# A change to a kernel

A Trainium2 kernel in raw Bass. Each change is traced through the code before it is run; then its result is given, and at the end why.

## The inputs

From the reference program:

~~~python
kernel_name = 'mk_xattn_ffn_d2_seqx_r8_838e70'
~~~

The reference program's inputs, by name, type and shape:

~~~text
x: float32 [128, 64, 128]
ctx_1024: float32 [128, 64, 128]
L0_xattn_igate_w: float32 [8, 384]
L0_xattn_igate_b: float32 [8]
L0_xattn_fgate_w: float32 [8, 384]
L0_xattn_fgate_b: float32 [8]
L0_xattn_ln_scale: float32 [128]
L0_ffn_router_w: float32 [8, 128]
L0_ffn_experts_bias: float32 [8]
L0_ffn_w1: float32 [8, 128, 256]
L0_ffn_w3: float32 [8, 128, 256]
L0_ffn_w2: float32 [8, 256, 128]
L0_ffn_sw1: float32 [1, 128, 256]
L0_ffn_sw3: float32 [1, 128, 256]
L0_ffn_sw2: float32 [1, 256, 128]
L1_xattn_Wq: float32 [128, 128]
L1_xattn_bq: float32 [128]
L1_xattn_Wk: float32 [128, 128]
L1_xattn_bk: float32 [128]
L1_xattn_Wv: float32 [128, 128]
L1_xattn_bv: float32 [128]
L1_xattn_Wp: float32 [128, 128]
L1_xattn_bp: float32 [128]
L1_ffn_w1: float32 [8, 128, 352]
L1_ffn_w3: float32 [8, 128, 352]
L1_ffn_w2: float32 [8, 352, 128]
~~~

## The kernel

This version passes the check below. Parts that the changes do not touch are left out, as marked.

~~~python
from contextlib import ExitStack
import numpy as np
import concourse.bass as bass
from concourse import mybir
F32 = mybir.dt.float32
BF16 = mybir.dt.bfloat16
F16 = mybir.dt.float16
U32 = mybir.dt.uint32
ACT = mybir.ActivationFunctionType
ALU = mybir.AluOpType
AX = mybir.AxisListType
B, S, D = 128, 64, 128
TOKENS = B * S
P = 128
TILES = 4
GROUP = TILES * P
GB = GROUP // S
GROUPS = TOKENS // GROUP
PAIRS = B // 2
LN_EPS = 1e-5
H0 = 8
DH0 = D // H0
HP0 = H0 // 2
VW0 = DH0 + 1
CELL_EPS = 1e-6
NSPLIT = 3
MASKED = -1.0e30
A_ROW = S
M_ROW = A_ROW + NSPLIT * 2 * HP0
DECAY_ROWS = M_ROW + NSPLIT * 2
DECAY_PAD = 96
# ... lines 32 to 42 left out
ONE = 1
SLOT_TILES = 2 * TOKENS // GROUP + E0 - 1
REGION = TOKENS + GROUP
# ... lines 46 to 49 left out
class Steps:
    def __init__(self, eng, sem):
        self.eng, self.sem, self.base, self.n = eng, sem, 0, 0
    def at(self, base):
        self.base, self.n = base, 0
    def __call__(self, ins):
        self.n += 1
        ins.then_inc(self.sem, 1)
        self.eng.wait_ge(self.sem, ONE + self.base + self.n)
class Semaphores:
    def __init__(self):
        self.rooms, self.named = {}, {}
    def clear(self, sp, phase):
        for sem in self.named[phase]:
            sp.sem_clear(sem)
    def free(self, phase):
        self.rooms.pop(phase).close()
class Room:
    def __init__(self, nc, ctx, sems, phase):
        self.nc, self.ctx, self.phase, self.all_sems, self.from_zero = nc, ctx, phase, [], []
        self.sems = sems.rooms.setdefault(phase, ExitStack())
        sems.named[phase] = self.all_sems
    def sb(self, name, shape, dt=F32):
        return self.ctx.enter_context(self.nc.sbuf_tensor(f"{self.phase}_{name}", shape, dt))
    def ps(self, name, shape):
        return self.ctx.enter_context(self.nc.psum_tensor(f"{self.phase}_{name}", shape, F32))
    def sem(self, name):
        self.all_sems.append(self.sems.enter_context(self.nc.semaphore(f"{self.phase}_{name}")))
        return self.all_sems[-1]
    def pool_dma_sem(self, name):
        sem = self.sem(name)
        self.from_zero.append(sem)
        return sem
    def start_at_one(self, sp):
        for sem in self.all_sems:
            if sem not in self.from_zero:
                sp.sem_inc(sem, ONE)
    def sem2(self, name):
        return [self.sem(f"{name}{k}") for k in range(2)]
def apart(eng):
    eng.nop(nofuse=True)
def by_unit(weights):
    return weights[:, :].rearrange("p (e h) -> p e h", e=UNITS0)
class SplitWeights:
    def __init__(self, nc, ctx, sems):
        r = self.room = Room(nc, ctx, sems, "split")
        N = UNITS0 * HID0
        self.names = ("w1", "w3", "w2")
        self.table = r.sb("table", [P, UNITS0, 6, HID0], F16)
        self.hi, self.lo = ([self.table[:, :, 2 * w + part, :] for w in range(3)] for part in range(2))
        self.tops, self.top = r.sb("tops", [P, 3]), r.sb("top", [P, 2])
        self.one, self.scales = r.sb("one", [1, 2]), r.sb("scales", [1, 4])
        self.ones, self.all, self.square = r.sb("ones", [1, P]), r.sb("all", [P, 4]), r.sb("square", [P, 1])
        self.unscale, self.to_hidden, self.y_unscale = (r.sb(n, [P, 1]) for n in ("unscale", "to_hidden", "y_unscale"))
        self.half, self.minus_half = r.sb("half", [P, 1]), r.sb("minus_half", [P, 1])
        self.ident = r.sb("ident", [P, P])
        self.loaded, self.step = r.sem("loaded"), r.sem("step")
        self.fed = r.sem("fed")
    def hold_raw(self, ctx):
        N = UNITS0 * HID0
        self.raw = [ctx.enter_context(self.room.nc.sbuf_tensor(f"split_{n}_raw", [P, N], F32)) for n in self.names]
    def load(self, sp, a):
        sp.dma_start(self.ident[:, :], a["ident"]).then_inc(self.loaded, 16)
        for w, name in enumerate(self.names):
            sp.dma_start(self.raw[w][:, :], a[name].rearrange("d e f -> d (e f)")).then_inc(self.loaded, 16)
    def largest(self, v):
        v.memset(self.ones[:, :], 1.0).then_inc(self.step, 1)
        v.wait_ge(self.loaded, ONE + 16 * 4)
        for w in range(3):
            v.tensor_reduce(self.tops[:, w:w + 1], self.raw[w][:, :], AX.X, ALU.max, apply_absolute_value=True).then_inc(self.step, 1)
# ... lines 120 to 126 stand in the diff
        step(v.tensor_reduce(self.one[:, :], ps[0:1, 0:2 * P].rearrange("o (n p) -> o n p", n=2), AX.X, ALU.max))
        step(v.tensor_scalar(self.scales[:, 2:4], self.one[:, :], TINY, 1.0 / W_TOP, ALU.max, ALU.mult))
        step(v.reciprocal(self.scales[:, 0:2], self.scales[:, 2:4]))
        v.wait_ge(self.fed, ONE + 2)
        step(v.tensor_copy(self.all[:, :], ps[:, 0:4]))
        bound = (D * W_TOP) ** 2 / H_TOP
        v.tensor_scalar(self.unscale[:, :], self.all[:, 2:3], 1.0 / X_SCALE, None, ALU.mult)
        v.tensor_scalar(self.to_hidden[:, :], self.all[:, 0:1], 1.0 / (X_SCALE * bound), None, ALU.mult)
        step(v.tensor_tensor(self.square[:, :], self.all[:, 2:3], self.all[:, 2:3], ALU.mult))
        step(v.scalar_tensor_tensor(out=self.y_unscale[:, :], in0=self.square[:, :], scalar=bound, in1=self.all[:, 3:4],
# ... lines 137 to 147 stand in the diff
            ins = pe.matmul(ps[0:1, n * P:(n + 1) * P], self.top[:, n:n + 1], self.ident[:, :], start=True, stop=True)
        ins.then_inc(self.fed, 1)
# ... lines 150 to 159 stand in the diff
class HeadBuffers:
    def __init__(self, nc, ctx, sems):
        r = self.room = Room(nc, ctx, sems, "heads")
        self.vheads = [r.sb(f"vheads{k}", [P, GB, HP1, 2, VW1]) for k in range(3)]
    def clear(self, v, blank):
        for k in range(3):
            v.memset(self.vheads[k][:, :, :, :, :], 0.0).then_inc(blank, 1)
        v.wait_ge(blank, ONE + 3)
        for k in range(3):
            for n in range(2):
                v.memset(self.vheads[k][n * S:(n + 1) * S, :, :, n, DH1:VW1], 1.0).then_inc(blank, 1)
class LayerNorm:
    def __init__(self, r):
        self.sums = [r.sb(f"sums{k}", [P, TILES, 6]) for k in range(2)]
        self.mv = [r.sb(f"mv{k}", [P, TILES, 2]) for k in range(2)]
        self.rstd = [r.sb(f"rstd{k}", [P, TILES]) for k in range(2)]
        self.shifted = [r.sb(f"shifted{k}", [P, TILES]) for k in range(2)]
        self.power = r.sb("power", [P, TILES])
        self.shifted_done, self.sums_done = r.sem("shifted_done"), r.sem("sums_done")
        self.var_done, self.rstd_done = r.sem("var_done"), r.sem("rstd_done")
# ... lines 180 to 196 left out
    def root(self, pool, n, k):
# ... lines 198 to 200 left out
        pool.tensor_scalar(self.shifted[k][:, :], self.mv[k][:, :, 1], LN_EPS, None, ALU.add).then_inc(self.shifted_done, 1)
# ... lines 202 to 212 left out
def over_groups(eng, step, n=GROUPS):
# ... lines 214 to 222 left out
def over_fours(eng, step, n=GROUPS):
# ... lines 224 to 226 left out
            step(j, q, False, 3)
        step(j + 1, 0, False, 3)
    for q in range(1, 4):
        step(n // 4 - 1, q, False, 3 - q)
def whole(t):
    return t[(slice(None),) * len(t.shape)]
def tiles_of(dram, g):
    return dram[bass.ds(g * GROUP, GROUP), :].rearrange("(t p) d -> p t d", p=P)
class Early:
    def __init__(self, nc, ctx):
# ... lines 237 to 243 stand in the diff
        wq, wk, wv, wkv = (r.sb(n, [D, 2 * H0]) for n in ("wq", "wk", "wv", "wkv"))
        bias = r.sb("bias", [2 * H0, 1])
        xn = [r.sb(f"xn{k}", [P, TILES, D]) for k in range(2)]
        rows = [r.sb(f"rows{k}", [2 * H0, GROUP]) for k in range(2)]
        ln = LayerNorm(r)
        psT = [r.ps(f"psT{k}", [P, GROUP]) for k in range(2)]
        psG = [r.ps(f"psG{k}", [P, GROUP]) for k in range(2)]
        const_in = r.sem("const_in")
        x_in, ctx_in = [r.sem(f"x_in{g}") for g in range(GROUPS)], [r.sem(f"ctx_in{g}") for g in range(GROUPS)]
# ... lines 253 to 258 stand in the diff
        def group(g):
# ... lines 260 to 278 stand in the diff
            for g in range(GROUPS):
                ln.root(pool, g, g % 2)
        @block.vector
        def _(v):
            def statistics(g):
                v.wait_ge(x_in[g], ONE + 16)
                ln.statistics(v, g, g % 2, res.x[:, group(g), :])
            def normalise(g):
                if g >= 2:
                    v.wait_ge(turned, ONE + g - 1)
                ln.apply(v, g, g % 2, res.x[:, group(g), :], xn[g % 2]).then_inc(xn_done, 1)
            statistics(0)
            v.wait_ge(const_in, ONE + 16 * len(consts))
            v.tensor_tensor(wkv[:, :], wk[:, :], wv[:, :], ALU.add).then_inc(const_in, 1)
            for g in range(GROUPS):
                if g + 1 < GROUPS:
# ... lines 295 to 300 stand in the diff
                pe.wait_ge(xn_done, ONE + g + 1)
                if g >= 2:
                    pe.wait_ge(xnT_done, ONE + g - 1)
                for t in range(TILES):
                    ins = pe.transpose(psT[g % 2][:, t * P:(t + 1) * P], xn[g % 2][:, t, :], ident[:, :])
                ins.then_inc(turned, 1)
            pe.wait_ge(const_in, ONE + 16 * len(consts) + 1)
            turn(0)
            for g in range(GROUPS):
                pe.wait_ge(ctx_in[g], ONE + 16)
                if g >= 2:
                    pe.wait_ge(rows_done, ONE + g - 1)
                pe.matmul(psG[g % 2][0:2 * H0, :], wkv[:, :], early.ctxT[:, tokens(g)], start=True, stop=False)
                if g + 1 < GROUPS:
# ... lines 315 to 320 stand in the diff
                act.wait_ge(turned, ONE + g + 1)
                act.activation(early.xnT[:, tokens(g)], psT[g % 2][:, :], ACT.Copy).then_inc(xnT_done, 1)
            act.wait_ge(const_in, ONE + 16 * len(consts))
            xnT_out(0)
            for g in range(GROUPS):
                if g + 1 < GROUPS:
                    xnT_out(g + 1)
                if g >= 2:
                    act.wait_ge(rows_stored[g % 2], ONE + 16 * (g // 2))
                act.wait_ge(summed, ONE + g + 1)
                act.activation(rows[g % 2][:, :], psG[g % 2][0:2 * H0, :], ACT.Identity, bias=bias[:, 0:1]).then_inc(rows_done, 1)
# ... lines 332 to 437 stand in the diff
        h, ln, ln_scale, h_done, y_done = cell.h, cell.ln, cell.ln_scale, cell.h_done, cell.y_done
# ... lines 439 to 447 stand in the diff
        def tokens(g):
            return slice(g * GROUP, (g + 1) * GROUP)
        def group(g):
# ... lines 451 to 491 stand in the diff
            cell.power_const(pool)
            for g in range(GROUPS):
                if g + 1 < GROUPS:
                    cell.begin(pool, g)
                    if g:
                        cell.finish(pool, g - 1)
                if g >= 5 and g % 2:
                    cell.next_root(pool, (g - 5) // 2, g - 5, g - 3)
        @block.tensor
        def _(pe):
            def scores(g, i):
                c, n_ = i % 2, TILES * g + i
                if n_ >= 2:
                    pe.wait_ge(decay_done, ONE + n_ - 1)
                pe.matmul(psA[c][:, :], dk[g % 2][:, i * P:(i + 1) * P], dq[g % 2][:, i, :], start=True, stop=True).then_inc(arg_done, 1)
                if n_ >= 2:
                    pe.wait_ge(cT_done, ONE + n_ - 1)
# ... lines 509 to 512 left out
                ins.then_inc(qk_done, 1)
            def values(g, i):
                c, n_ = i % 2, TILES * g + i
                pe.wait_ge(cT_done, ONE + n_ + 1)
                if i == 0:
                    pe.wait_ge(vals_in[g % 2], ONE + 16 * (g // 2 + 1))
                if g >= 2:
                    pe.wait_ge(h_done, ONE + g - 1)
                for m in range(HP0):
                    for b2 in range(2):
                        at, col = (i % 2) * H0 * VW0 + 2 * m * VW0, (b2 * HP0 + m) * S
                        ins = pe.matmul(psV[g % 2][i // 2][b2 * S:(b2 + 1) * S, at:at + 2 * VW0], cT[c][:, col:col + S],
                                        vals[g % 2][:, (2 * i + b2) * HP0 + m, :, :].rearrange("p n w -> p (n w)"), start=True, stop=True)
                ins.then_inc(values_done, 1)
            for g in range(GROUPS):
                pe.wait_ge(a_in[g % 2], ONE + 16 * (g // 2 + 1))
                pe.wait_ge(m_in[g % 2], ONE + 16 * (g // 2 + 1))
                pe.wait_ge(queries_done, ONE + g + 1)
                pe.wait_ge(keys_in[g % 2], ONE + 16 * (g // 2 + 1))
                scores(g, 0)
                if g:
                    values(g - 1, TILES - 1)
                scores(g, 1)
                for i in range(2, TILES):
                    values(g, i - 2)
                    scores(g, i)
                values(g, TILES - 2)
            values(GROUPS - 1, TILES - 1)
        @block.scalar
        def _(act):
# ... lines 543 to 561 stand in the diff
                if more:
                    spread_queries(g + 1, (0, 1))
                decays(g, 1)
                if g >= 2:
                    cell.apply(act, g - 2)
                decays(g, 2)
                if more:
                    spread_queries(g + 1, (2, 3))
                decays(g, 3)
            cell.apply(act, GROUPS - 2)
        @block.vector
        def _(v):
            steps = Steps(v, norm_step)
            def weigh(g, i):
                c, n_ = i % 2, TILES * g + i
                v.wait_ge(qk_done, ONE + n_ + 1)
                v.wait_ge(decay_done, ONE + n_ + 1)
                if n_ >= 2:
                    v.wait_ge(values_done, ONE + n_ - 1)
                v.scalar_tensor_tensor(out=cT[c][:, :], in0=psS[c][:, :], scalar=float(DH0) ** -0.5,
                                       in1=decay[c][:, :], op0=ALU.mult, op1=ALU.mult).then_inc(cT_done, 1)
            def divide(g):
                k = g % 2
                v.wait_ge(values_done, ONE + TILES * (g + 1))
# ... lines 586 to 619 left out
class Cell:
    def __init__(self, nc, ctx, sems, res):
        r = self.room = Room(nc, ctx, sems, "cell")
        self.res = res
        self.ln_scale = r.sb("ln_scale", [P, D])
        self.h, self.y = [r.sb(f"h{k}", [P, TILES, D]) for k in range(2)], [r.sb(f"y{k}", [P, TILES, D]) for k in range(2)]
        self.ln = LayerNorm(r)
        self.minus, self.start = [r.sb(f"minus{k}", [P, TILES]) for k in range(2)], [r.sb(f"start{k}", [P, TILES]) for k in range(2)]
        self.h_done, self.minus_done, self.start_done = r.sem("h"), r.sem("minus"), r.sem("start")
        self.y_done, self.ys_done, self.tail_done = r.sem("y"), r.sem("ys"), r.sem("tail")
        self.next_sums, self.next_step = r.sb("next_sums", [P, TILES, 6]), r.sem("next_step")
        self.shifted, self.power, self.rstd = (r.sb(f"next_{n}", [P, GROUPS * TILES]) for n in ("shifted", "power", "rstd"))
        self.root_step, self.rstd_done = r.sem("root_step"), r.sem("next_rstd")
        self.xn = [r.sb(f"xn{k}", [P, TILES, D]) for k in range(2)]
    def begin(self, pool, g):
# ... lines 635 to 638 left out
        pool.tensor_scalar(self.minus[k][:, :], self.ln.mv[k][:, :, 0], -1.0, None, ALU.mult).then_inc(self.minus_done, 1)
        pool.wait_ge(self.minus_done, ONE + g + 1)
        pool.wait_ge(self.ln.rstd_done, ONE + g + 1)
        pool.tensor_tensor(self.start[k][:, :], self.minus[k][:, :], self.ln.rstd[k][:, :], ALU.mult).then_inc(self.start_done, 1)
    def apply(self, act, g):
# ... lines 644 to 648 left out
        for t in range(TILES):
            ins = act.activation(self.y[k][:, t, :], self.h[k][:, t, :], ACT.Identity, bias=self.start[k][:, t:t + 1],
                                 scale=self.ln.rstd[k][:, t:t + 1])
# ... lines 652 to 684 left out
class MoeInputs:
    def __init__(self, nc, ctx, sems, a, split):
        r = self.room = Room(nc, ctx, sems, "moe_in")
        self.ident = split.ident
        self.router, self.bias, self.iota = r.sb("router", [D, E0]), r.sb("bias", [P, E0]), r.sb("iota", [P, E0])
        self.earlier, self.every = r.sb("earlier", [P, P], BF16), r.sb("every", [P, P], BF16)
        self.region, self.region8 = r.sb("region", [P, TILES * E0]), r.sb("region8", [P, E0])
        self.steps512 = r.sb("steps512", [P, GROUPS])
        self.order, self.ones8 = r.sb("order", [P, SLOT_TILES]), r.sb("ones8", [P, E0])
        self.loaded = r.sem("loaded")
        self.consts = ((self.router, a["router"]), (self.bias, a["router_b"]), (self.iota, a["iota"]),
                       (self.earlier, a["earlier"].bitcast(BF16)), (self.every, a["every"].bitcast(BF16)),
                       (self.region, a["region"]), (self.region8, a["region8"]), (self.steps512, a["steps512"]),
                       (self.order, a["order"]), (self.ones8, a["ones8"]))
    def load(self, sp):
        for dst, src in self.consts:
            sp.dma_start(whole(dst), src).then_inc(self.loaded, 16)
class Routing:
    def __init__(self, nc, ctx):
        self.x = ctx.enter_context(nc.sbuf_tensor("res_x", [P, GROUPS * TILES, D], F32))
        self.row = ctx.enter_context(nc.sbuf_tensor("res_row", [P, GROUPS * TILES, 2], U32))
        self.slot = ctx.enter_context(nc.sbuf_tensor("res_slot", [P, GROUPS * TILES, 2], U32))
        self.cw = ctx.enter_context(nc.sbuf_tensor("res_cw", [P, GROUPS * TILES, 2], F32))
        self.mv = ctx.enter_context(nc.sbuf_tensor("res_mv", [P, GROUPS * TILES, 2], F32))
def phase_moe(nc, sems, a, s, sw, res, front, given, raw, cell):
    T4 = TILES * E0
    UNITS = GROUPS + SLOT_TILES
    NB, NW, AHEAD = 6, 4, 4
    with ExitStack() as ctx:
        r = Room(nc, ctx, sems, "moe")
        ident, router, bias, iota, earlier, every = front.ident, front.router, front.bias, front.iota, front.earlier, front.every
        region, region8, steps512, order, ones8 = front.region, front.region8, front.steps512, front.order, front.ones8
        xn = cell.xn + [r.sb(f"xn{k}", [P, TILES, D]) for k in range(2, 4)]
        xnT = [r.sb(f"xnT{k}", [D, GROUP]) for k in range(2)]
# ... lines 719 to 724 left out
        either = [r.sb(f"either{k}", [P, TILES, E0], BF16) for k in range(2)]
# ... lines 726 to 734 left out
        rows, owners = r.sb("rows", [P, SLOT_TILES], U32), r.sb("owners", [P, SLOT_TILES], U32)
# ... lines 736 to 752 left out
        xn_done, turned, x_hi_done, x_lo_done = r.sem("xn"), r.sem("turned"), r.sem("x_hi"), r.sem("x_lo")
# ... lines 754 to 756 left out
        hi_done, lo_done, y_done, added = r.sem2("hi"), r.sem2("lo"), r.sem("y"), r.sem("added")
# ... lines 758 to 761 left out
        block = ctx.enter_context(nc.Block())
# ... lines 763 to 765 left out
        def _(sp):
# ... lines 767 to 779 left out
            def load(j):
                b, u = j % NB, GROUPS + j
                row = sp.value_load(rows[0:1, j:j + 1], min_val=0, max_val=E0 * REGION)
                if j >= NB:
                    sp.wait_ge(turned, ONE + u - NB + 1)
                sp.dma_start(xs[b][:, :, :], s["xs"][bass.ds(row, GROUP), :].rearrange(
                    "(p t) d -> p t d", p=P)).then_inc(xs_in[b], 16)
# ... lines 787 to 799 left out
        def _(pool):
            def scatter(g):
                pool.wait_ge(placed, ONE + g + 1)
                for t in range(TILES):
                    for n in range(2):
                        at = res.row[:, g * TILES + t, n:n + 1]
# ... lines 806 to 823 left out
        def _(pe):
            def turn(u):
# ... lines 826 to 831 left out
                for t in range(TILES):
                    src = xn[u % 4] if j < 0 else xs[j % NB]
# ... lines 834 to 1142 left out
        self.ident, self.identb = front.ident, r.sb("identb", [P, P], BF16)
        self.wq, self.wk, self.wv, self.wp = (r.sb(n, [D, D]) for n in ("wq", "wk", "wv", "wp"))
        self.bq, self.bk, self.bvs, self.bp = r.sb("bq", [D, 1]), r.sb("bk", [D, 1]), r.sb("bvs", [D, P]), r.sb("bp", [P, D])
        self.qmask, self.kmask = r.sb("qmask", [D, 2]), r.sb("kmask", [D, 4])
        self.ctxT = r.sb("ctxT", [D, GROUP + TOKENS])
# ... lines 1148 to 1154 left out
    def load(self, sp):
        for dst, src in self.consts:
            sp.dma_start(whole(dst), src).then_inc(self.loaded, 16)
        for n in range(len(CTX_PARTS) - 1):
            first, last = CTX_PARTS[n] * GROUP, CTX_PARTS[n + 1] * GROUP
            sp.dma_start(self.ctxT[:, GROUP + first:GROUP + last], self.a["ctxT"][:, first:last]).then_inc(self.loaded, 16)
def phase_attention(nc, sems, a, s, hb, res, ffn, given, raw, sw, cell):
    HN, HM, HR = 2, 4, 2
    RH = D // HR
    with ExitStack() as ctx:
        r = Room(nc, ctx, sems, "attn")
        ident, identb, vraw = given.ident, given.identb, given.ctxT
        wq, wp, bq, bk, bvs, bp = given.wq, given.wp, given.bq, given.bk, given.bvs, given.bp
        qmask, kmask = given.qmask, given.kmask
# ... lines 1169 to 1171 left out
        QUARTER, KEYS = HR * HM * P, GB * HM * S
        probT = [spare[:, c * QUARTER:(c + 1) * QUARTER].rearrange("p (r b m q) -> p r b m q", r=HR, b=2, m=HM // 2) for c in range(2)]
        rows_at = lambda n: spare[:, 2 * QUARTER + n * GROUP:2 * QUARTER + (n + 1) * GROUP]
        xnT, headsT = vraw[:, TOKENS:TOKENS + GROUP], rows_at(0)
# ... lines 1176 to 1179 left out
        queries = [r.sb(f"queries{q}", [D, GB, HN, S]) for q in range(3)]
        last = 2 * QUARTER + 4 * GROUP
        keys = [spare[:, last:last + KEYS].rearrange("p (b m t) -> p b m t", b=GB, m=HM), *(r.sb(f"keys{q}", [D, GB, HM, S]) for q in range(1, 3))]
        vheads = hb.vheads
        last += KEYS
        peak = spare[:, last:last + HR * GB * HM].rearrange("p (r b m) -> p r b m", r=HR, b=GB)
# ... lines 1186 to 1188 left out
        parts, shift = bits[:, 0:P].rearrange("p (r w b m) -> p r w b m", r=HR, w=2, b=GB), bits[:, P:2 * P]
# ... lines 1190 to 1198 left out
        parts_done, turned, shift_done = r.sem("parts"), r.sem("turned"), r.sem("shift")
        scores_done, prob_done, values_done = r.sem("scores"), r.sem("prob"), r.sem("values")
# ... lines 1201 to 1203 left out
        block = ctx.enter_context(nc.Block())
# ... lines 1205 to 1389 left out
            def tokens(g):
                return slice(g * GROUP, (g + 1) * GROUP)
# ... lines 1392 to 1457 left out
        def _(v):
# ... lines 1459 to 1570 left out
def unit_rows(dram, p, h):
    e, half = FFN_ORDER[p] // 2, FFN_ORDER[p] % 2
    rows = dram.rearrange("(b s) d -> b s d", s=S)
    return rows[half * S:(half + 1) * S, e * C1 + h * TILES:e * C1 + (h + 1) * TILES, :]
class Ffn:
    def __init__(self, nc, ctx, sems, cell, front, raw):
        NC = len(CHUNKS1)
        r = self.room = Room(nc, ctx, sems, "ffn")
        self.ident = front.ident
        at = 6 * GROUP
# ... lines 1581 to 1589 left out
        self.xn_done, self.turned, self.xnT_done = r.sem("xn"), r.sem("turned"), r.sem("xnT")
        self.up_done, self.silu_done, self.h_done = r.sem("up"), r.sem("silu"), r.sem("h")
        self.y_done, self.out_done, self.stored = r.sem("y"), r.sem("out"), r.sem2("stored")
    def load(self, sp, s, p):
        for h in range(2):
            sp.dma_start(self.x[p % 4][h * S:(h + 1) * S, :, :], unit_rows(s["x3"], p, h)).then_inc(self.x_in[p % 4], 16)
    def load_weights(self, sp, a, e):
        w = e % 3
        for dst, src in ((self.w1, "f1"), (self.w3, "f3")):
# ... lines 1599 to 1607 left out
def phase_ffn(nc, sems, a, s, early, x3_stored, spare):
    UNITS = 2 * E1
    NC = len(CHUNKS1)
    with ExitStack() as ctx:
# ... lines 1612 to 1614 left out
        xnT = [spare[:, k * GROUP:(k + 1) * GROUP] for k in range(2, 4)]
# ... lines 1616 to 1624 left out
        block = ctx.enter_context(nc.Block())
        @block.sync
        def _(sp):
# ... lines 1628 to 1647 left out
        def _(pool):
            for p in range(1, UNITS):
                ln.root(pool, p, p % 2)
        @block.tensor
        def _(pe):
# ... lines 1653 to 1675 left out
            for p in range(UNITS):
                e = FFN_ORDER[p] // 2
                pe.wait_ge(early.w_in[e % 3], ONE + 48 * (e // 3 + 1))
# ... lines 1679 to 1688 left out
        def _(act):
            def xnT_out(p):
                act.wait_ge(early.turned, ONE + p + 1)
                if p >= 2:
                    act.wait_ge(up_done, ONE + NC * (p - 1))
                act.activation(xnT[p % 2][:, :], psT[:, :], ACT.Copy).then_inc(xnT_done, 1)
# ... lines 1695 to 1708 left out
        def _(v):
            def gated(p, c):
# ... lines 1711 to 1714 left out
                v.tensor_tensor(hT[p % 2][c][0:m, :], act_g[c][0:m, :], psU[c][0:m, :], ALU.mult).then_inc(h_done, 1)
            def out_(p):
# ... lines 1717 to 1719 left out
                v.tensor_tensor(out[p % 2][:, :, :], psY[:, :, :], x[p % 4][:, :, :], ALU.add).then_inc(out_done, 1)
# ... lines 1721 to 1731 left out
SCRATCH = {
    "gates": ([B, 2 * H0, S], F32),
    "m_rows": ([NSPLIT * 2, B * HP0 * S], BF16),
    "a_rows": ([NSPLIT * 2 * HP0, TOKENS], BF16),
    "xs": ([SLOT_ROWS, D], F32),
    "ys": ([SLOT_TILES * GROUP, D], F32),
    "x3": ([TOKENS, D], F32),
}
def build(nc, a, out):
    s = {n: nc.dram_tensor(f"scratch_{n}", shape, dt).ap() for n, (shape, dt) in SCRATCH.items()}
    s["out"] = out
    sems = Semaphores()
    with ExitStack() as shared:
        res = Routing(nc, shared)
        split = SplitWeights(nc, shared, sems)
        front = MoeInputs(nc, shared, sems, a, split)
# ... lines 1748 to 1760 stand in the diff
        heads = HeadBuffers(nc, shared, sems)
        ffn = Ffn(nc, shared, sems, cell, front, raw)
        x3_stored = phase_attention(nc, sems, a, s, heads, res, ffn, given, raw, split, cell)
        phase_ffn(nc, sems, a, s, ffn, x3_stored, raw)
    for phase in list(sems.rooms):
        sems.free(phase)
def bf16_bits(constant):
    return (constant.view(np.uint32) >> 16).astype(np.uint16)
def layouts(i):
    i = {n: np.asarray(v) for n, v in i.items()}
    ctx = i["ctx_1024"].reshape(TOKENS, D)
    rows = lambda v: np.broadcast_to(v, (P, v.shape[0]))
    gates = [i["L0_xattn_igate_w"], i["L0_xattn_fgate_w"]]
    gate = lambda n: np.concatenate([w[:, n * D:(n + 1) * D].T for w in gates], 1)
    units = lambda w, sw: np.concatenate([i[w], i[sw]], 0)
    values = ctx.reshape(B, S, HP0, 2, DH0).transpose(3, 1, 0, 2, 4)
# ... lines 1777 to 1782 left out
    keys = np.zeros((DECAY_PAD, GROUP), np.float32)
    keys[0:S] = np.tile(np.eye(S), (1, 2 * TILES))
    keys[M_ROW:DECAY_ROWS] = np.tile(np.repeat(np.eye(2), S, 1), (NSPLIT, TILES))
    queries = np.zeros((DECAY_PAD, TILES, H0 * S), np.float32)
    queries[0:S] = np.where(t[:, None] <= np.tile(t, H0)[None], 0.0, MASKED)[:, None, :]
    queries[A_ROW:M_ROW] = np.tile(np.arange(2 * HP0)[:, None] == pair_of[None], (NSPLIT, 1))[:, None, :]
# ... lines 1789 to 1791 left out
    qmask = (head[:, None] % 8 // 4 == np.arange(2)[None]).astype(np.float32) * np.float32(SCALE1)
# ... lines 1793 to 1798 left out
    return {
# ... lines 1800 to 1816 left out
        "region": rows(np.tile(np.arange(E0, dtype=np.float32) * REGION, TILES)),
# ... lines 1818 to 1844 left out
~~~

## The check

Each version is built for the chip and then run in the instruction-level simulator with its race detector on. The run must end, and the outputs must be finite and agree with the reference within bounds. A version can fail by a data race, a semaphore race, a deadlock, NaN or inf, wrong values, a read of memory that it has not written, or a refusal by the build. The simulator fills memory that was never written with NaN and refuses most reads of bytes that still belong to an earlier tile. The race detector takes semaphore waits and drains, with what follows from them, as order. Queue order serves between TensorE's matmuls and transposes, except in the row-tile case below; on another engine it does not order a compute instruction's write after an earlier compute instruction's read, whatever the distance. It also counts as data races, when nothing orders them, two engines on one PSUM bank and 32-partition quadrant, reads included; two matmuls from different row tiles of one tiling mode into one bank and quadrant; and two Pool instructions in which different Q7 cores both read or both write the same 16 partitions, the cores being counted from each operand's start partition. A wait on an engine's compute instruction covers its earlier compute instructions. Most reads of SBUF or PSUM bytes last written under another tensor's name are refused, padding included.

## Change 1, to the kernel above

~~~diff
--- before.py
+++ after.py
@@ -120,7 +120,7 @@
         v.wait_ge(self.step, ONE + 4)
         v.tensor_reduce(self.top[:, 0:1], self.tops[:, 0:2], AX.X, ALU.max).then_inc(self.step, 1)
         v.tensor_copy(self.top[:, 1:2], self.tops[:, 2:3]).then_inc(self.step, 1)
-    def prepare_vector(self, v, ps):
+    def scale_vector(self, v, ps):
         step = Steps(v, self.step)
         step.at(6)
         v.wait_ge(self.fed, ONE + 1)
@@ -137,11 +137,10 @@
                                     op0=ALU.mult, op1=ALU.mult))
         v.tensor_scalar(self.half[:, :], self.y_unscale[:, :], 0.5, None, ALU.mult)
         v.tensor_scalar(self.minus_half[:, :], self.y_unscale[:, :], -0.5, None, ALU.mult)
-        for w in range(3):
-            v.wait_ge(self.fed, ONE + 2 + w + 1)
-            ins = v.scalar_tensor_tensor(out=self.lo[w], in0=by_unit(self.raw[w]), scalar=self.scale_of(w),
-                                         in1=self.hi[w], op0=ALU.mult, op1=ALU.subtract)
-        step(ins)
+    def low_weight(self, v, w):
+        v.wait_ge(self.fed, ONE + 2 + w + 1)
+        v.scalar_tensor_tensor(out=self.lo[w], in0=by_unit(self.raw[w]), scalar=self.scale_of(w),
+                               in1=self.hi[w], op0=ALU.mult, op1=ALU.subtract).then_inc(self.step, 1)
     def prepare_tensor(self, pe, ps):
         pe.wait_ge(self.step, ONE + 6)
         for n in range(2):
@@ -150,10 +149,9 @@
         pe.wait_ge(self.step, ONE + 9)
         pe.matmul(ps[:, 0:4], self.ones[:, :], self.scales[:, :], start=True, stop=True).then_inc(self.fed, 1)
         pe.wait_ge(self.step, ONE + 10)
-    def prepare_scalar(self, act):
+    def high_weight(self, act, w):
         act.wait_ge(self.step, ONE + 10)
-        for w in range(3):
-            act.activation(self.hi[w], by_unit(self.raw[w]), ACT.Identity, scale=self.scale_of(w)).then_inc(self.fed, 1)
+        act.activation(self.hi[w], by_unit(self.raw[w]), ACT.Identity, scale=self.scale_of(w)).then_inc(self.fed, 1)
     def scale_of(self, w):
         n = 1 if w == 2 else 0
         return self.all[:, n:n + 1]
@@ -237,7 +235,46 @@
         buf = lambda name, shape: ctx.enter_context(nc.sbuf_tensor(f"early_{name}", shape, F32))
         self.xnT, self.ctxT = buf("xnT", [D, TOKENS]), buf("ctxT", [D, TOKENS])
         self.floor = buf("floor", [P, PAIRS, H0])
-def phase_gates(nc, sems, a, s, res, early, split):
+class Fore:
+    def __init__(self, nc, ctx, sems, early):
+        r = self.room = Room(nc, ctx, sems, "fore")
+        at = [0]
+        def view(columns, rows=D):
+            at[0] += columns
+            return early.ctxT[0:rows, at[0] - columns:at[0]]
+        N = H0 * S
+        self.keys = [view(GB * 2 * S).rearrange("p (b n t) -> p b n t", b=GB, n=2) for k in range(2)]
+        self.vals = [view(GB * HP0 * 2 * VW0).rearrange("p (b n w) -> p b n w", b=GB * HP0, n=2)]
+        self.dk = [view(GROUP // 2, DECAY_PAD).bitcast(BF16) for k in range(2)]
+        self.dq = [view(TILES * N // 2, DECAY_PAD).bitcast(BF16).rearrange("p (i n) -> p i n", i=TILES) for k in range(2)]
+        self.queries = [view(GB * HP0 * S).rearrange("p (b m t) -> p b m t", b=GB, m=HP0)]
+        self.qmask = r.sb("qmask", [D, HP0])
+        self.const_in, self.queries_done = r.sem("const_in"), r.sem("queries")
+        self.a_in, self.m_in, self.keys_in, self.vals_in = r.sem2("a_in"), r.sem2("m_in"), r.sem2("keys_in"), r.sem2("vals_in")
+        self.early = early
+    def load_consts(self, sp, a, cell):
+        for k in range(2):
+            sp.dma_start(self.dk[k][:, :], a["decay_keys"].bitcast(BF16)).then_inc(self.const_in, 16)
+            sp.dma_start(self.dq[k][:, :, :], a["decay_queries"].bitcast(BF16)).then_inc(self.const_in, 16)
+        for dst, src in ((self.qmask, "qmask0"), (cell.ln_scale, "ln_scale")):
+            sp.dma_start(dst[:, :], a[src]).then_inc(self.const_in, 16)
+    def load_keys(self, sp, a, g):
+        sp.dma_start(self.keys[g % 2][:, :, :, :], a["keys0"][:, g * GB:(g + 1) * GB, :, :]).then_inc(self.keys_in[g % 2], 16)
+    def load_values(self, sp, a, g, vals):
+        sp.dma_start(vals[:, :, :, :], a["values"][:, g * GB * HP0:(g + 1) * GB * HP0, :, :]).then_inc(self.vals_in[g % 2], 16)
+    def load_decay(self, sp, s, g):
+        N = H0 * S
+        sp.dma_start(self.dk[g % 2][A_ROW:M_ROW, :], s["a_rows"][:, g * GROUP:(g + 1) * GROUP]).then_inc(self.a_in[g % 2], 16)
+        sp.dma_start(self.dq[g % 2][M_ROW:DECAY_ROWS, :, :].rearrange("r i n -> r (i n)"),
+                     s["m_rows"][:, g * TILES * N:(g + 1) * TILES * N]).then_inc(self.m_in[g % 2], 16)
+    def spread(self, act, queries, g, part):
+        for m in part:
+            ins = act.activation(queries[:, :, m, :], self.early.xnT[:, g * GROUP:(g + 1) * GROUP].rearrange("p (b t) -> p b t", b=GB),
+                                 ACT.Identity, scale=self.qmask[:, m:m + 1])
+        if part[-1] == HP0 - 1:
+            ins.then_inc(self.queries_done, 1)
+def phase_front(nc, sems, a, s, res, early, split, fore, cell, moe_front):
+    N = H0 * S
     with ExitStack() as ctx:
         r = Room(nc, ctx, sems, "gates")
         ident = r.sb("ident", [P, P])
@@ -253,6 +290,21 @@
         xn_done, turned, summed = r.sem("xn_done"), r.sem("turned"), r.sem("summed")
         xnT_done, rows_done, rows_stored = r.sem("xnT_done"), r.sem("rows_done"), r.sem2("rows_stored")
         consts = ((ident, "ident"), (wq, "gate_wq"), (wk, "gate_wk"), (wv, "gate_wv"), (bias, "gate_b"))
+        d = Room(nc, ctx, sems, "decay")
+        keep, drop = d.sb("keep", [B, N]), d.sb("drop", [B, N])
+        gates = d.sb("gates", [B, 2 * N])
+        ig, fg = gates[:, 0:N], gates[:, N:2 * N]
+        t1, t2, t3 = (d.sb(n, [B, N]) for n in ("t1", "t2", "t3"))
+        logf, cs, am, peak = (d.sb(n, [B, N]) for n in ("logf", "cs", "am", "peak"))
+        neg_peak, neg_max = t2, t3
+        m_parts = d.sb("m_parts", [B, NSPLIT, N], BF16)
+        a_parts = d.sb("a_parts", [B, NSPLIT, N], BF16)
+        rest = logf
+        psE, psW = d.ps("psE", [P, H0 * PAIRS]), d.ps("psW", [P, 512])
+        gates_in, scan_in = d.sem("gates_in"), d.sem("scan_in")
+        dve_step, dve_done, act_step = d.sem("dve_step"), d.sem("dve_done"), d.sem("act_step")
+        floor_turned, m_done, a_done = d.sem("floor_turned"), d.sem("m_done"), d.sem("a_done")
+        a_stored, m_stored = d.sem("a_stored"), d.sem("m_stored")
         block = ctx.enter_context(nc.Block())
         def tokens(g):
             return slice(g * GROUP, (g + 1) * GROUP)
@@ -260,19 +312,46 @@
             return slice(g * TILES, (g + 1) * TILES)
         @block.sync
         def _(sp):
-            r.start_at_one(sp)
-            split.room.start_at_one(sp)
             def load_x(g):
                 sp.dma_start(res.x[:, group(g), :], a["x"][tokens(g), :].rearrange("(t p) d -> p t d", p=P)).then_inc(x_in[g], 16)
             load_x(0)
             for dst, src in consts:
                 sp.dma_start(dst[:, :], a[src]).then_inc(const_in, 16)
             load_x(1)
+            r.start_at_one(sp)
             for g in range(GROUPS):
                 sp.dma_start(early.ctxT[:, tokens(g)], a["ctxT"][:, tokens(g)]).then_inc(ctx_in[g], 16)
                 if g + 2 < GROUPS:
                     load_x(g + 2)
             split.load(sp, a)
+            sp.dma_start(keep[:, :], a["scan_keep"]).then_inc(scan_in, 16)
+            sp.dma_start(drop[:, :], a["scan_drop"]).then_inc(scan_in, 16)
+            for room in (split.room, d, fore.room, cell.room, moe_front.room):
+                room.start_at_one(sp)
+            for k in range(2):
+                sp.wait_ge(rows_stored[k], ONE + 16 * (GROUPS // 2))
+            sp.dma_start(gates[:, :], s["gates"].rearrange("b h t -> b (h t)")).then_inc(gates_in, 16)
+            sp.wait_ge(summed, ONE + GROUPS)
+            fore.load_consts(sp, a, cell)
+            fore.load_keys(sp, a, 0)
+            fore.load_values(sp, a, 0, fore.vals[0])
+            fore.load_keys(sp, a, 1)
+            for n in range(NSPLIT):
+                sp.wait_ge(a_done, ONE + n + 1)
+                for c in range(2):
+                    at = (2 * n + c) * HP0
+                    sp.dma_start(s["a_rows"][at:at + HP0, :].rearrange("m (i z) -> i m z", z=P),
+                                 a_parts[c::2, n, :].rearrange("i (m z) -> i m z", z=P)).then_inc(a_stored, 16)
+            for n in range(NSPLIT):
+                sp.wait_ge(m_done, ONE + n + 1)
+                for c in range(2):
+                    sp.dma_start(s["m_rows"][2 * n + c].rearrange("(b m t) -> b m t", m=HP0, t=S),
+                                 m_parts[:, n, :].rearrange("b (m h t) -> b m h t", m=HP0, h=2)[:, :, c, :]).then_inc(m_stored, 16)
+            sp.wait_ge(fore.const_in, ONE + 16 * 6)
+            sp.wait_ge(a_stored, ONE + 16 * 2 * NSPLIT)
+            sp.wait_ge(m_stored, ONE + 16 * 2 * NSPLIT)
+            for g in range(2):
+                fore.load_decay(sp, s, g)
         @block.gpsimd
         def _(pool):
             ln.power_const(pool)
@@ -295,6 +374,35 @@
                     statistics(g + 1)
                 normalise(g)
             split.largest(v)
+            split.scale_vector(v, psW)
+            step = Steps(v, dve_step)
+            v.wait_ge(gates_in, ONE + 16)
+            v.scalar_tensor_tensor(out=t1[:, :], in0=fg, scalar=-1.0, in1=fg, op0=ALU.mult, op1=ALU.max).then_inc(dve_done, 1)
+            v.wait_ge(act_step, ONE + 1)
+            v.tensor_scalar(t3[:, :], t2[:, :], 1.0, None, ALU.add).then_inc(dve_done, 1)
+            split.low_weight(v, 0)
+            v.wait_ge(scan_in, ONE + 32)
+            v.wait_ge(act_step, ONE + 2)
+            step(v.scalar_tensor_tensor(out=logf[:, :], in0=fg, scalar=0.0, in1=t1[:, :], op0=ALU.min, op1=ALU.subtract))
+            step(v.tensor_tensor_scan(cs[:, :], keep[:, :], logf[:, :], 0.0, ALU.mult, ALU.add))
+            step(v.tensor_tensor(am[:, :], ig, cs[:, :], ALU.subtract))
+            def part(whole, parts, n, done):
+                v.tensor_copy(parts[:, n, :], whole[:, :]).then_inc(done, 1)
+                if n < NSPLIT - 1:
+                    v.wait_ge(done, ONE + n + 1)
+                    step(v.tensor_tensor(rest[:, :], whole[:, :], parts[:, n, :], ALU.subtract))
+            part(am, a_parts, 0, a_done)
+            part(rest, a_parts, 1, a_done)
+            part(rest, a_parts, 2, a_done)
+            step(v.tensor_tensor_scan(peak[:, :], drop[:, :], am[:, :], 0.0, ALU.add, ALU.max))
+            step(v.tensor_scalar(neg_peak[:, :], peak[:, :], -1.0, None, ALU.mult))
+            v.tensor_tensor(neg_max[:, :], neg_peak[:, :], cs[:, :], ALU.subtract).then_inc(dve_done, 1)
+            v.wait_ge(a_done, ONE + 3)
+            part(neg_peak, m_parts, 0, m_done)
+            part(rest, m_parts, 1, m_done)
+            part(rest, m_parts, 2, m_done)
+            split.low_weight(v, 1)
+            split.low_weight(v, 2)
         @block.tensor
         def _(pe):
             def turn(g):
@@ -315,6 +423,13 @@
                     turn(g + 1)
                 pe.wait_ge(xnT_done, ONE + g + 1)
                 pe.matmul(psG[g % 2][0:2 * H0, :], wq[:, :], early.xnT[:, tokens(g)], start=False, stop=True).then_inc(summed, 1)
+            split.prepare_tensor(pe, psW)
+            pe.wait_ge(dve_done, ONE + 3)
+            for h in range(H0):
+                for b2 in range(2):
+                    ins = pe.matmul(psE[b2 * S:(b2 + 1) * S, h * PAIRS:(h + 1) * PAIRS], neg_max[:, h * S:(h + 1) * S],
+                                    ident[:, b2::2], start=True, stop=True)
+            ins.then_inc(floor_turned, 1)
         @block.scalar
         def _(act):
             def xnT_out(g):
@@ -332,106 +447,24 @@
                 act.wait_ge(rows_done, ONE + g + 1)
                 act.dma_start(s["gates"][g * GB:(g + 1) * GB].rearrange("b h t -> h b t"),
                               rows[g % 2][:, :].rearrange("h (b t) -> h b t", b=GB)).then_inc(rows_stored[g % 2], 16)
-            for k in range(2):
-                act.wait_ge(rows_stored[k], ONE + 16 * (GROUPS // 2))
-def phase_decay(nc, sems, a, s, split, early):
-    N = H0 * S
-    with ExitStack() as ctx:
-        r = Room(nc, ctx, sems, "decay")
-        ident = r.sb("ident", [P, P])
-        keep, drop = r.sb("keep", [B, N]), r.sb("drop", [B, N])
-        gates = r.sb("gates", [B, 2 * N])
-        ig, fg = gates[:, 0:N], gates[:, N:2 * N]
-        t1, t2, t3 = (r.sb(n, [B, N]) for n in ("t1", "t2", "t3"))
-        logf, cs, am, peak = (r.sb(n, [B, N]) for n in ("logf", "cs", "am", "peak"))
-        neg_peak, neg_max = t2, t3
-        m_parts = r.sb("m_parts", [B, NSPLIT, N], BF16)
-        a_parts = r.sb("a_parts", [B, NSPLIT, N], BF16)
-        rest = r.sb("rest", [B, N])
-        psE, psW = r.ps("psE", [P, H0 * PAIRS]), r.ps("psW", [P, 512])
-        gates_in, const_in = r.sem("gates_in"), r.sem("const_in")
-        dve_step, dve_done, act_step = r.sem("dve_step"), r.sem("dve_done"), r.sem("act_step")
-        turned, m_done, a_done = r.sem("turned"), r.sem("m_done"), r.sem("a_done")
-        a_stored, m_stored = r.sem("a_stored"), r.sem("m_stored")
-        block = ctx.enter_context(nc.Block())
-        @block.sync
-        def _(sp):
-            sems.clear(sp, "gates")
-            r.start_at_one(sp)
-            sp.dma_start(gates[:, :], s["gates"].rearrange("b h t -> b (h t)")).then_inc(gates_in, 16)
-            sp.dma_start(keep[:, :], a["scan_keep"]).then_inc(const_in, 16)
-            sp.dma_start(drop[:, :], a["scan_drop"]).then_inc(const_in, 16)
-            sp.dma_start(ident[:, :], a["ident"]).then_inc(const_in, 16)
-            for n in range(NSPLIT):
-                sp.wait_ge(m_done, ONE + n + 1)
-                for c in range(2):
-                    sp.dma_start(s["m_rows"][2 * n + c].rearrange("(b m t) -> b m t", m=HP0, t=S),
-                                 m_parts[:, n, :].rearrange("b (m h t) -> b m h t", m=HP0, h=2)[:, :, c, :]).then_inc(m_stored, 16)
-            sp.wait_ge(m_stored, ONE + 16 * 2 * NSPLIT)
-        @block.vector
-        def _(v):
-            step = Steps(v, dve_step)
-            v.wait_ge(gates_in, ONE + 16)
-            v.scalar_tensor_tensor(out=t1[:, :], in0=fg, scalar=-1.0, in1=fg, op0=ALU.mult, op1=ALU.max).then_inc(dve_done, 1)
-            v.wait_ge(act_step, ONE + 1)
-            v.tensor_scalar(t3[:, :], t2[:, :], 1.0, None, ALU.add).then_inc(dve_done, 1)
-            v.wait_ge(const_in, ONE + 48)
-            v.wait_ge(act_step, ONE + 2)
-            step(v.scalar_tensor_tensor(out=logf[:, :], in0=fg, scalar=0.0, in1=t1[:, :], op0=ALU.min, op1=ALU.subtract))
-            step(v.tensor_tensor_scan(cs[:, :], keep[:, :], logf[:, :], 0.0, ALU.mult, ALU.add))
-            step(v.tensor_tensor(am[:, :], ig, cs[:, :], ALU.subtract))
-            def part(whole, parts, n, done):
-                v.tensor_copy(parts[:, n, :], whole[:, :]).then_inc(done, 1)
-                if n < NSPLIT - 1:
-                    v.wait_ge(done, ONE + n + 1)
-                    step(v.tensor_tensor(rest[:, :], whole[:, :], parts[:, n, :], ALU.subtract))
-            part(am, a_parts, 0, a_done)
-            part(rest, a_parts, 1, a_done)
-            part(rest, a_parts, 2, a_done)
-            step(v.tensor_tensor_scan(peak[:, :], drop[:, :], am[:, :], 0.0, ALU.add, ALU.max))
-            step(v.tensor_scalar(neg_peak[:, :], peak[:, :], -1.0, None, ALU.mult))
-            v.tensor_tensor(neg_max[:, :], neg_peak[:, :], cs[:, :], ALU.subtract).then_inc(dve_done, 1)
-            v.wait_ge(a_done, ONE + 3)
-            part(neg_peak, m_parts, 0, m_done)
-            part(rest, m_parts, 1, m_done)
-            part(rest, m_parts, 2, m_done)
-            split.prepare_vector(v, psW)
-        @block.scalar
-        def _(act):
+            split.high_weight(act, 0)
             act.wait_ge(dve_done, ONE + 1)
             act.activation(t2[:, :], t1[:, :], ACT.Exp, scale=-1.0).then_inc(act_step, 1)
             act.wait_ge(dve_done, ONE + 2)
             act.activation(t1[:, :], t3[:, :], ACT.Ln).then_inc(act_step, 1)
-            for n in range(NSPLIT):
-                act.wait_ge(a_done, ONE + n + 1)
-                for c in range(2):
-                    at = (2 * n + c) * HP0
-                    act.dma_start(s["a_rows"][at:at + HP0, :].rearrange("m (i z) -> i m z", z=P),
-                                  a_parts[c::2, n, :].rearrange("i (m z) -> i m z", z=P)).then_inc(a_stored, 16)
-            act.wait_ge(turned, ONE + 1)
+            split.high_weight(act, 1)
+            split.high_weight(act, 2)
+            act.wait_ge(fore.const_in, ONE + 16 * 6)
+            fore.spread(act, fore.queries[0], 0, (0, 1, 2, 3))
+            act.wait_ge(floor_turned, ONE + 1)
             act.activation(early.floor[:, :, :], psE[:, :].rearrange("p (h i) -> p i h", h=H0), ACT.Exp)
-            split.prepare_scalar(act)
-            act.wait_ge(a_stored, ONE + 16 * 2 * NSPLIT)
-        @block.tensor
-        def _(pe):
-            pe.wait_ge(const_in, ONE + 48)
-            pe.wait_ge(dve_done, ONE + 3)
-            for h in range(H0):
-                for b2 in range(2):
-                    ins = pe.matmul(psE[b2 * S:(b2 + 1) * S, h * PAIRS:(h + 1) * PAIRS], neg_max[:, h * S:(h + 1) * S],
-                                    ident[:, b2::2], start=True, stop=True)
-            ins.then_inc(turned, 1)
-            split.prepare_tensor(pe, psW)
-def phase_mlstm(nc, sems, a, s, early, res, front, cell):
+def phase_mlstm(nc, sems, a, s, early, res, front, cell, fore):
     N = H0 * S
     with ExitStack() as ctx:
         r = Room(nc, ctx, sems, "mlstm")
-        qmask = r.sb("qmask", [D, HP0])
-        keys = [r.sb(f"keys{k}", [D, GB, 2, S]) for k in range(2)]
-        queries = [r.sb(f"queries{k}", [D, GB, HP0, S]) for k in range(2)]
-        vals = [r.sb(f"vals{k}", [P, GB * HP0, 2, VW0]) for k in range(2)]
-        dk = [r.sb(f"dk{k}", [DECAY_PAD, GROUP], BF16) for k in range(2)]
-        dq = [r.sb(f"dq{k}", [DECAY_PAD, TILES, N], BF16) for k in range(2)]
+        keys, dk, dq = fore.keys, fore.dk, fore.dq
+        queries = [*fore.queries, r.sb("queries1", [D, GB, HP0, S])]
+        vals = [*fore.vals, r.sb("vals1", [P, GB * HP0, 2, VW0])]
         decay = [r.sb(f"decay{k}", [P, N]) for k in range(2)]
         cT = [r.sb(f"cT{k}", [P, N]) for k in range(2)]
         norm, inv = r.sb("norm", [P, TILES, H0]), r.sb("inv", [P, TILES, H0])
@@ -439,9 +472,7 @@
         psA = [r.ps(f"psA{k}", [P, N]) for k in range(2)]
         psS = [r.ps(f"psS{k}", [P, N]) for k in range(2)]
         psV = [[r.ps(f"psV{k}{i}", [P, 512]) for i in range(2)] for k in range(2)]
-        const_in = r.sem("const_in")
-        a_in, m_in, keys_in, vals_in = r.sem2("a_in"), r.sem2("m_in"), r.sem2("keys_in"), r.sem2("vals_in")
-        queries_done = r.sem("queries")
+        a_in, m_in, keys_in, vals_in, queries_done = fore.a_in, fore.m_in, fore.keys_in, fore.vals_in, fore.queries_done
         arg_done, qk_done, decay_done, cT_done = r.sem("arg"), r.sem("qk"), r.sem("decay"), r.sem("cT")
         values_done, norm_step = r.sem("values"), r.sem("norm_step")
         block = ctx.enter_context(nc.Block())
@@ -451,41 +482,18 @@
             return slice(g * TILES, (g + 1) * TILES)
         @block.sync
         def _(sp):
+            r.start_at_one(sp)
+            fore.load_values(sp, a, 1, vals[1])
+            front.load(sp)
+            sems.clear(sp, "gates")
             sems.clear(sp, "decay")
-            r.start_at_one(sp)
-            cell.room.start_at_one(sp)
-            front.room.start_at_one(sp)
-            for k in range(2):
-                sp.dma_start(dk[k][:, :], a["decay_keys"].bitcast(BF16)).then_inc(const_in, 16)
-                sp.dma_start(dq[k][:, :, :], a["decay_queries"].bitcast(BF16)).then_inc(const_in, 16)
-            for dst, src in ((qmask, "qmask0"), (ln_scale, "ln_scale")):
-                sp.dma_start(dst[:, :], a[src]).then_inc(const_in, 16)
-            def load_keys(g):
-                if g >= 2:
-                    sp.wait_ge(qk_done, ONE + TILES * (g - 1))
-                sp.dma_start(keys[g % 2][:, :, :, :], a["keys0"][:, g * GB:(g + 1) * GB, :, :]).then_inc(keys_in[g % 2], 16)
-            def load_values(g):
-                if g >= 2:
-                    sp.wait_ge(values_done, ONE + TILES * (g - 1))
-                sp.dma_start(vals[g % 2][:, :, :, :], a["values"][:, g * GB * HP0:(g + 1) * GB * HP0, :, :]).then_inc(vals_in[g % 2], 16)
-            def load_decay(g):
-                if g >= 2:
-                    sp.wait_ge(arg_done, ONE + TILES * (g - 1))
-                sp.dma_start(dk[g % 2][A_ROW:M_ROW, :], s["a_rows"][:, tokens(g)]).then_inc(a_in[g % 2], 16)
-                sp.dma_start(dq[g % 2][M_ROW:DECAY_ROWS, :, :].rearrange("r i n -> r (i n)"),
-                             s["m_rows"][:, g * TILES * N:(g + 1) * TILES * N]).then_inc(m_in[g % 2], 16)
-            load_keys(0)
-            load_values(0)
-            load_keys(1)
-            load_values(1)
-            sp.wait_ge(const_in, ONE + 16 * 6)
-            for g in range(GROUPS):
-                load_decay(g)
-                if g >= 2:
-                    load_keys(g)
-                    load_values(g)
-                if g == 2:
-                    front.load(sp)
+            for g in range(2, GROUPS):
+                sp.wait_ge(arg_done, ONE + TILES * (g - 1))
+                fore.load_decay(sp, s, g)
+                sp.wait_ge(qk_done, ONE + TILES * (g - 1))
+                fore.load_keys(sp, a, g)
+                sp.wait_ge(values_done, ONE + TILES * (g - 1))
+                fore.load_values(sp, a, g, vals[g % 2])
         @block.gpsimd
         def _(pool):
             ln.power_const(pool)
@@ -543,19 +551,13 @@
             def spread_queries(g, part):
                 if g >= 2:
                     act.wait_ge(qk_done, ONE + TILES * (g - 1))
-                for m in part:
-                    ins = act.activation(queries[g % 2][:, :, m, :], early.xnT[:, tokens(g)].rearrange("p (b t) -> p b t", b=GB),
-                                         ACT.Identity, scale=qmask[:, m:m + 1])
-                if part[-1] == HP0 - 1:
-                    ins.then_inc(queries_done, 1)
+                fore.spread(act, queries[g % 2], g, part)
             def decays(g, i):
                 c, n_ = i % 2, TILES * g + i
                 act.wait_ge(arg_done, ONE + n_ + 1)
                 if n_ >= 2:
                     act.wait_ge(cT_done, ONE + n_ - 1)
                 act.activation(decay[c][:, :], psA[c][:, :], ACT.Exp).then_inc(decay_done, 1)
-            act.wait_ge(const_in, ONE + 16 * 6)
-            spread_queries(0, (0, 1, 2, 3))
             for g in range(GROUPS):
                 more = g + 1 < GROUPS
                 decays(g, 0)
@@ -1748,13 +1750,13 @@
         cell = Cell(nc, shared, sems, res)
         with ExitStack() as start:
             early = Early(nc, start)
+            fore = Fore(nc, start, sems, early)
             with ExitStack() as raw:
                 split.hold_raw(raw)
-                phase_gates(nc, sems, a, s, res, early, split)
-                phase_decay(nc, sems, a, s, split, early)
-                sems.free("gates")
-            phase_mlstm(nc, sems, a, s, early, res, front, cell)
+                phase_front(nc, sems, a, s, res, early, split, fore, cell, front)
+            phase_mlstm(nc, sems, a, s, early, res, front, cell, fore)
             sems.free("decay")
+            sems.free("gates")
         given = AttnInputs(nc, shared, sems, a, front)
         raw = shared.enter_context(nc.sbuf_tensor("raw_keys", [D, TOKENS], F32))
         phase_moe(nc, sems, a, s, split, res, front, given, raw, cell)
~~~

### Trace

1. The hunks in diff order.
 - `prepare_vector` becomes `scale_vector` plus `low_weight(w)`. `prepare_scalar` becomes `high_weight(w)`. Semaphores `split.step` and `split.fed`.
 - New `Fore`: keys, vals[0], dk, dq and queries[0] as views of `early.ctxT`, a `qmask` tensor, and semaphores const_in, queries, a_in, m_in, keys_in, vals_in.
 - `phase_front` merges gates and decay in one block: new room `d`, banks psE and psW, `rest = logf`, `r.start_at_one` moved behind three groups of DMAs.
 - SP there gains the constant loads, parts stores and `load_decay` for g = 0, 1.
 - Vector, TensorE and ScalarE gain the decay work.
 - `phase_mlstm` uses `fore`'s buffers; it clears "gates" and "decay" itself.
 - `build` creates `fore` and frees gates after decay.

2. Do the views fit? keys take 2*1024 columns, vals 8*4*2*17 = 1088, dk 2*256, dq 2*1024, queries 2048. The sum is 7744 of 8192. Bitcast, dq has 2048 BF16 columns = 4*512 and dk 512. All views carry one tensor name, `early_ctxT`, so no byte changes name. DMA writes whole dk and dq tiles of 96 rows first, then rows 64:88 and 88:94.

3. Can `fore` overwrite ctxT while TensorE reads it? SP runs `sp.wait_ge(summed, ONE + GROUPS)`, with GROUPS 16. `summed` rises on the second matmul of each group, and that wait covers the earlier `wkv` matmul too. ScalarE writes `fore.queries[0]` only after `act.wait_ge(fore.const_in, ONE + 16 * 6)`; those six DMAs are issued behind the `summed` wait. The xnT that it reads was finished before `summed` rose, so the same chain orders it.

4. Banks: psT 2, psG 2, psE 1 (512 fp32), psW 1: six of eight. psE is written by TensorE and read by ScalarE after `floor_turned`. psW: TensorE's second product waits step 9, after vector's row read at step 7; the copy out waits `fed` ONE+2. No two engines are loose on a bank.

5. Space in `phase_front`: decay's private tensors total about 28 KiB beside early's 66 KiB, res_x's 32 KiB and the smaller rooms; UNITS0 and HID0 are in left-out lines, so the total cannot be formed. `rest` and the second ident vanish.

6. Aliases. `rest = logf`: logf is last read by the `cs` scan, which is a `step` with its wait; the first `rest` write follows the am step. Before the m parts write `rest`, vector waits `a_done` ONE+3, covering the last read. neg_peak = t2: its reader is the t3 op, covered by dve_done 2, which ScalarE waits before act_step 2, which vector waits. neg_max = t3: read by Ln, covered by act_step 2. Each alias closes.

7. Counts in split. `step`: 4 in `largest`, 2 more, then 7, 8, 9 and 10 at the copy of `all`. `high_weight` waits ONE+10, so `all` is written. `fed`: TensorE gives 1 and 2, high weights 3, 4, 5. `low_weight(0)` waits ONE+3, (1) ONE+4, (2) ONE+5. The last vector wait on lo is gone; no reader of lo stands in this block.

8. Deadlock? ScalarE ends its rows, then `high_weight(0)` needs step 10, which needs vector and TensorE only. Vector then needs `gates_in`: SP issues it after `rows_stored` of 16*8 each, whose DMAs ScalarE issued before. Vector t1, ScalarE Exp, vector t3, `low_weight(0)` (fed already 3), ScalarE Ln, vector logf. ScalarE then waits fore.const_in from SP, which after `rows_stored` waits only `summed`. `floor_turned` needs dve_done 3, after the a parts; TensorE is already past `prepare_tensor`. SP's a_done and m_done follow vector's order. No cycle.

9. `phase_mlstm` loop. For g = 2: arg_done ONE+4, qk_done ONE+4, values_done ONE+4. The fourth value of group 0 is emitted after `scores(1, 0)`, which needs groups 0 and 1 loaded, as they were. For g = 15: 56 each; `values(13, 3)` follows `scores(14, 0)`, loaded in trip 14. vals_in, keys_in and a_in still count 16*(g//2+1). Free of deadlock.

10. Does an in-flight transfer outlive its memory? a_stored, m_stored and rows_stored are awaited by SP at full counts. The a_in and m_in loads may cross the block end, but their destination stays owned by `start` and TensorE waits for them.

11. Can a wait be met before SP's start increment? In the front, x_in waits ONE+16, needing both the DMA and SP's one; the same holds for const_in and loaded. DMA increments and SP's increment merely add. xn_done may follow x_in in SP's list, so TensorE's wait for 2 might be met by vector's first two rather than SP's plus one. Either way vector's first is included, so data stay right. Room `d` is started before `gates_in` is issued, and `fore` before its DMAs.

12. The sharper spot is mlstm: `r.start_at_one(sp)` is no longer ahead of TensorE's first loads, because a_in and keys_in live in `fore`. TensorE may raise `arg_done` for n = 0 and 1 before SP's increment, and ScalarE's wait for 2 could be met by {SP, first} or {first, second}. The first matmul is in each set. For n = 1 the wait is 3, and only SP plus two can meet it, because TensorE stops at decay_done ONE+1 before its third. So no wait passes too early, although the count is reachable two ways; a strict detector could object here. SP's increments stand at the very head of its block, before any DMA.

13. Clears: "gates" and "decay" are cleared in mlstm, after the front block has ended; every wait on them is in that block. The printed lines show no later wait on them.

14. Weighing: data order, banks, counts and aliases all close on printed lines. The riskiest new access is the `fore` views over ctxT, closed by `sp.wait_ge(summed, ONE + GROUPS)`. The remaining exposure is the unordered start increment of step 12, a possible semaphore race and not one that makes data wrong. The forecast is a pass, with a semaphore race as the chief alternative.

Verdict before the run: it passes the check (chance of passing: 57 in 100).

### Result

The version failed with a semaphore race.

~~~text
SemaphoreRace: Activation (I-2451) waits for semaphore $181 mlstm_arg >= 2, which can be met by SP (I-1002) (incremented it to 1), PE (I-1424) (incremented it to 2) and also by PE (I-1424) (incremented it to 2), PE (I-1427) (incremented it to 3): on hardware the wait may pass after either.
~~~

## Trying a fix

Step 12: `mlstm_arg` takes SP I-1002 unordered beside PE I-1424 and I-1427, so Activation I-2451's `>= 2` has two sets. A repair must put PE behind SP's `r.start_at_one`. Step 11's `xn_done` shares the slip: `load_x(1)` belongs behind its start.

~~~diff
--- before.py
+++ after.py
@@ -318,6 +318,6 @@
             for dst, src in consts:
                 sp.dma_start(dst[:, :], a[src]).then_inc(const_in, 16)
+            r.start_at_one(sp)
             load_x(1)
-            r.start_at_one(sp)
             for g in range(GROUPS):
                 sp.dma_start(early.ctxT[:, tokens(g)], a["ctxT"][:, tokens(g)]).then_inc(ctx_in[g], 16)
@@ -484,4 +484,5 @@
         def _(sp):
             r.start_at_one(sp)
+            sp.sem_inc(fore.const_in, ONE)
             fore.load_values(sp, a, 1, vals[1])
             front.load(sp)
@@ -533,4 +534,5 @@
                                         vals[g % 2][:, (2 * i + b2) * HP0 + m, :, :].rearrange("p n w -> p (n w)"), start=True, stop=True)
                 ins.then_inc(values_done, 1)
+            pe.wait_ge(fore.const_in, ONE + 16 * 6 + 1)
             for g in range(GROUPS):
                 pe.wait_ge(a_in[g % 2], ONE + 16 * (g // 2 + 1))
~~~

`fore.const_in` stands at 97 and reaches 98 only by SP's new increment, behind all its mlstm starts. TensorE, whose results start every other mlstm count, waits for 98. In the front, vector's second `xn_done` now follows a transfer issued after the starts. No buffer or semaphore is added, and SP waits on nothing before signalling, so no deadlock arises. A hidden race in left-out lines remains the main risk. Chance of passing: 82 in 100.

The patched version passed the check.

The run confirms that the patch cures the fault (not run on a chip): TensorE waits for SP's starts, giving up its independence of them. The try's "`xn_done` shares the slip" is false: `normalise(1)` follows `statistics(2)`, whose `load_x(2)` already came after the starts. So moving `load_x(1)` adds needless order and gives up its early issue; no run tested that hunk alone. The try's "A repair must put PE behind SP's `r.start_at_one`" is too strict for this wait: holding TensorE's second increment until ScalarE's wait has passed would also leave only one set that can meet it, and that was not run.

## Why change 1 failed

The simulator's rule for this wait: an increment that it did not count must be ordered after that wait or after the increments it counted. Before the change, SP issued TensorE's loads behind `r.start_at_one(sp)`.

On a chip (not run), both sets contain the first matmul. A late start increment only lowers a count, so the code shows neither an early pass nor a hang. Only the checker objects.

The trace in hindsight. Step 12 found the very pair, "{SP, first} or {first, second}", and then set it aside because "no wait passes too early". That judges data safety, while the check lists "a semaphore race" as a failure of its own. The removed order was printed: the old block ran `r.start_at_one(sp)` before `load_decay(g)`, the new one before only `vals[1]`, `front.load(sp)`, the clears and the loads from group 2 on. Step 14 then ranked a reachable failure below a pass. Other semaphores of that room, such as `decay_done`, were open likewise; the patched version's one wait on TensorE closes them too.

Step 11 is false on `xn_done`. Vector's second increment comes in `normalise(1)`, after `statistics(2)` has waited on `x_in[2]`, and `load_x(2)` is issued after `r.start_at_one(sp)`. So its first two increments cannot replace SP's, and the moved start in "gates" was safe for that wait. Step 8 is false where it says that step 10 "needs vector and TensorE only": `largest` also waits for `loaded`, which SP's DMAs and start increment raise. SP issues those before its first wait, so no cycle follows.

To carry over. When loads move into an earlier block, check whether they were what ordered a semaphore's start increment before its producers. If a wait can then be met by two different sets of increments, this check fails it even where both sets are safe for the data.
